# A change to a kernel

A Trainium2 kernel in Tile for eight cores. Each change is traced through the code before it is run; then its result is given, and at the end why.

## The inputs

From the reference program:

~~~python
kernel_name = 'mk_seq_preln_d1_jaxref_r2_464dff'
~~~

The reference program's inputs, by name, type and shape, before any split over the cores:

~~~text
L0_attn_x: bfloat16 [8, 1024, 512]
L0_attn_Wd_q_w: bfloat16 [512, 256]
L0_attn_Wd_q_b: bfloat16 [256]
L0_attn_Wu_q_w: bfloat16 [256, 512]
L0_attn_Wu_q_b: bfloat16 [512]
L0_attn_Wq_r_w: bfloat16 [256, 512]
L0_attn_Wq_r_b: bfloat16 [512]
L0_attn_Wk_r_w: bfloat16 [512, 512]
L0_attn_Wk_r_b: bfloat16 [512]
L0_attn_Wd_kv_w: bfloat16 [512, 256]
L0_attn_Wd_kv_b: bfloat16 [256]
L0_attn_Wu_k_w: bfloat16 [256, 512]
L0_attn_Wu_k_b: bfloat16 [512]
L0_attn_Wu_v_w: bfloat16 [256, 512]
L0_attn_Wu_v_b: bfloat16 [512]
L0_attn_Wo_w: bfloat16 [512, 512]
L0_attn_Wo_b: bfloat16 [512]
L0_ffn_W_r: bfloat16 [512, 512]
L0_ffn_W_k: bfloat16 [512, 512]
L0_ffn_W_v: bfloat16 [512, 512]
L0_ffn_mu_r: bfloat16 [512]
L0_ffn_mu_k: bfloat16 [512]
~~~

## The kernel

This version passes the check below.

~~~python
import numpy as np
from concourse import mybir
BF = mybir.dt.bfloat16
F16 = mybir.dt.float16
F32 = mybir.dt.float32
I32 = mybir.dt.int32
AF = mybir.ActivationFunctionType
OP = mybir.AluOpType
AX = mybir.AxisListType
S, D, H, DH = 1024, 512, 16, 32
NT = S // 128
SCALE = float(1.0 / np.sqrt(528.0))
EPS = 1e-5
ALPHA = 3.6
SQRT_MAGIC = 0x1FBD1DF5
CHUNKS = [(0, 256), (256, 256), (512, 256), (768, 128), (896, 128)]
GROUPS = [1, 2, 3, 0]
PERIOD = 4
def input_shard_spec():
    return {"L0_attn_x": (("core_a", "core_b", "hbm"), None, None)}
def _tables():
    pos = np.arange(S, dtype=np.float32)[:, None]
    ids = np.arange(D // 2, dtype=np.float32)
    theta = (np.float32(10000.0) ** (-2.0 * ids) / (D // 2)).astype(np.float32)
    r = pos * theta[None, :]
    cos, sin = np.cos(r).astype(np.float32), np.sin(r).astype(np.float32)
    tab = np.zeros((128, S), np.float32)
    for i in range(16):
        tab[2 * i] = cos[:, i] - 1.0
        tab[2 * i + 1] = cos[:, i] - 1.0
        tab[32 + 2 * i] = -sin[:, i]
        tab[32 + 2 * i + 1] = sin[:, i]
    tab[64:] = tab[:64]
    fold = np.zeros((128, 2, 128), np.float32)
    for i in range(32):
        for k in range(2):
            fold[64 * k + i, k, i] = 1.0
            fold[64 * k + 32 + i, k, i] = 1.0
    ind = np.zeros((128, 128), np.float32)
    for p in range(128):
        b = (p // 32) ^ 1
        ind[p, 32 * b:32 * b + 32] = ALPHA * ALPHA
    return tab, fold, ind, np.eye(128, dtype=np.float32)
def kernel(tc, ins, outs):
    nc = tc.nc
    out = outs[0]
    I = lambda n: ins["L0_attn_" + n]
    npdt = lambda d: mybir.dt.np(d)
    tab, fold, ind, eye = _tables()
    tab_d = nc.inline_tensor(tab, name="rope_tab")
    fold_d = nc.inline_tensor(fold.astype(npdt(F16)), name="fold_tab")
    eyeh_d = nc.inline_tensor(eye.astype(npdt(F16)), name="eye_h")
    eyeb_d = nc.inline_tensor(eye.astype(npdt(BF)), name="eye_b")
    ind_d = nc.inline_tensor(ind, name="ind_tab")
    with (
        tc.sbuf_pool(name="const", bufs=1) as cp,
        tc.sbuf_pool(name="act", bufs=1) as ap,
        tc.sbuf_pool(name="work", bufs=2) as wp,
        tc.sbuf_pool(name="pexp", bufs=7) as pexp,
        tc.psum_pool(name="pss", bufs=2) as pss,
        tc.psum_pool(name="psa", bufs=2) as psa,
        tc.psum_pool(name="psx", bufs=2) as psx,
    ):
        x_sb = ap.tile([128, NT, D], BF, name="x_sb")
        xv = I("x")[0].rearrange("(t p) d -> p t d", p=128)
        def xload(t, n):
            nc.sync.dma_start(out=x_sb[:, t:t + n, :], in_=xv[:, t:t + n, :])
        def cload(shape, dt, src, name, eng=None):
            t = cp.tile(shape, dt, name=name)
            (eng or nc.sync).dma_start(out=t[:], in_=src)
            return t
        def wload(name, kt, n, eng=None):
            return cload([128, kt, n], BF, I(name).rearrange("(k p) n -> p k n", p=128), "w_" + name, eng)
        def bload(ap_, n, name, eng=None):
            return cload([128, n], BF, ap_.rearrange("(k p) -> p k", p=128), "b_" + name, eng)
        def tload(src, kt, name, eng):
            w = cp.tile([128, kt, 512], BF, name=name)
            for k in range(kt):
                eng.dma_start_transpose(w[:, k, :], src[:, k * 128:(k + 1) * 128])
            return w
        xload(0, 2)
        wdkvT = tload(I("Wd_kv_w"), 2, "wdkvT", nc.scalar)
        eyeh = cload([128, 128], F16, eyeh_d[:, :], "eyeh")
        wukv = cp.tile([128, 4, 512], BF, name="wukv")
        wuk, wuv = wukv[:, 0:2, :], wukv[:, 2:4, :]
        nc.scalar.dma_start(out=wuk, in_=I("Wu_k_w").rearrange("(k p) n -> p k n", p=128))
        xload(2, 2)
        eyeb = cload([128, 128], BF, eyeb_d[:, :], "eyeb")
        wkr = cp.tile([128, 4, 512], BF, name="wkr")
        nc.scalar.dma_start(out=wkr[:], in_=I("Wk_r_w").rearrange("(k p) n -> p k n", p=128))
        xload(4, 2)
        wdq = wload("Wd_q_w", 4, 256, nc.scalar)
        b_dq = bload(I("Wd_q_b"), 2, "dq", nc.scalar)
        xload(6, 2)
        wuqr = cp.tile([128, 4, 512], BF, name="wuqr")
        wuq, wqr = wuqr[:, 0:2, :], wuqr[:, 2:4, :]
        nc.sync.dma_start(out=wuq, in_=I("Wu_q_w").rearrange("(k p) n -> p k n", p=128))
        nc.sync.dma_start(out=wqr, in_=I("Wq_r_w").rearrange("(k p) n -> p k n", p=128))
        indt = cload([128, 128], F32, ind_d[:, :], "indt")
        b_uq = bload(I("Wu_q_b"), 4, "uq")
        b_qr = bload(I("Wq_r_b"), 4, "qr")
        wdkv = wload("Wd_kv_w", 4, 256)
        nc.sync.dma_start(out=wuv, in_=I("Wu_v_w").rearrange("(k p) n -> p k n", p=128))
        b_dkv = bload(I("Wd_kv_b"), 2, "dkv")
        b_uv = bload(I("Wu_v_b"), 4, "uv")
        b_o = cload([1, 512], BF, I("Wo_b")[None, :], "b_o")
        wo = wload("Wo_w", 4, 512)
        tabt = cload([128, S], F32, tab_d[:, :], "tabt")
        foldt = cload([128, 2, 128], F16, fold_d[:, :, :], "foldt")
        rbt = {}
        for nm in ("Wq_r_b", "Wk_r_b"):
            rbt[nm] = cload([1, 32], BF, I(nm)[0:32][None, :], "rbt" + nm)
        mu_r = bload(ins["L0_ffn_mu_r"], 4, "mur")
        mu_k = bload(ins["L0_ffn_mu_k"], 4, "muk")
        mhalf = cp.tile([128, 8], F32, name="mhalf")
        nc.gpsimd.memset(mhalf[:], -0.5)
        tiny = cp.tile([128, 8], F32, name="tiny")
        nc.gpsimd.memset(tiny[:], 0.0)
        nc.scalar.activation(tiny[:], tiny[:], AF.Exp)
        q_aug = ap.tile([128, 8, S], F16, name="q_aug")
        k_aug = ap.tile([128, 8, S], F16, name="k_aug")
        neg2 = float(np.array([-1.0, -1.0], np.float16).view(np.float32)[0])
        def aug_init(g, eng):
            for a in range(2):
                r0 = 64 * a + 32
                eng.memset(q_aug[r0:r0 + 32, 2 * g:2 * g + 2, :].bitcast(F32), 0.0)
                eng.memset(k_aug[r0:r0 + 32, 2 * g:2 * g + 2, :].bitcast(F32), neg2)
        onerow = cp.tile([1, 512], F16, name="onerow")
        v_aug = ap.tile([128, NT, H, 33], F16, name="v_aug")
        xnT = ap.tile([128, 4, S], F16, name="xnT", tag="ev0")
        xb = x_sb[:].bitcast(F16)
        xn2T = ap.tile([128, 4, 16 + S], F16, name="xn2T")
        rcall = ap.tile([128, 128], F32, name="rcall")
        wqS = cp.tile([128, 2, 512], F16, name="wqS")
        ctall = ap.tile([128, 4, S], F16, name="ctall", tag="ev1")
        ctq, ckv = ctall[:, 0:2, :], ctall[:, 2:4, :]
        wkE = cp.tile([128, 4, 512], F16, name="wkE")
        scn = [0]
        def scratch(shape=(128, 512), dt=F32):
            scn[0] += 1
            pool, tag = ((pss, "sc"), (psx, "px"), (psx, "px"), (pss, "sc"), (psx, "px"), (psa, "av"))[scn[0] % 5]
            return pool.tile(list(shape), dt, name="scr", tag=tag)
        GA = GROUPS[0]
        def fold(g, pre=False):
            p = (scratch() if pre else misc()).rearrange("p (c n) -> p c n", c=4)
            cs = slice(g * 128, g * 128 + 128)
            for c in range(4):
                for j in range(2):
                    nc.tensor.matmul(p[:, c, :], wdkvT[:, j, c * 128:(c + 1) * 128], wuk[:, j, cs], start=(j == 0), stop=False)
                nc.tensor.matmul(p[:, c, :], eyeb[:], wkr[:, c, cs], start=False, stop=True)
            if pre:
                nc.scalar.copy(wkE[:, :, cs], p[:])
            else:
                nc.vector.tensor_copy(wkE[:, :, cs], p[:])
        mv = ap.tile([128, NT, 2], F32, name="mv")
        ve1 = ap.tile([128, NT], F32, name="ve1")
        rs1 = ap.tile([128, NT], F32, name="rs1")
        def ln_stats(t, n):
            for u in range(t, t + n):
                st = wp.tile([128, 6], F32, name="st")
                nc.vector.bn_stats(st[:], x_sb[:, u, :])
                nc.vector.bn_aggr(mv[:, u, :], st[:])
            nc.vector.tensor_scalar_add(ve1[:, t:t + n], mv[:, t:t + n, 1], EPS)
            nc.gpsimd.tensor_tensor(rs1[:, t:t + n], ve1[:, t:t + n], mhalf[:, 0:n], op=OP.pow)
        xns = {}
        def ln_x(t):
            xn = wp.tile([128, D], F16, name="xn", bufs=4)
            nc.vector.tensor_scalar(xn[:], x_sb[:, t, :], mv[:, t, 0:1], rs1[:, t:t + 1], op0=OP.subtract, op1=OP.mult)
            xns[t] = xn
        def ln_t(t):
            xn = xns[t]
            pt = scratch((128, 4, 128), F16)
            for c in range(4):
                nc.tensor.transpose(pt[:, c, :], xn[:, c * 128:(c + 1) * 128], eyeh[:])
            nc.scalar.copy(xnT[:, :, t * 128:(t + 1) * 128], pt[:])
        bqv = cp.tile([128, 4], F32, name="bqv")
        bdt = cp.tile([128, 4], F32, name="bdt")
        bdf = {"q": bdt[:, 0:2], "kv": bdt[:, 2:4]}
        def bias_prep():
            for cs in (slice(GA * 128, GA * 128 + 128), slice(0, GA * 128), slice(GA * 128 + 128, 512)):
                if cs.stop > cs.start:
                    nc.gpsimd.tensor_tensor(wqS[:, :, cs], wuq[:, :, cs], wqr[:, :, cs], op=OP.add)
        kst_t, qst_t, ind_t, mean_t, rope_t = {}, {}, {}, {}, {}
        tailst = {"on": False, "n": 0}
        def misc(dt=F32):
            if tailst["on"]:
                tailst["n"] += 1
                if tailst["n"] % 2:
                    return pss.tile([128, 512], dt, name="pxs", tag="sc")
            return psx.tile([128, 512], dt, name="px", tag="px")
        def evac(o, p):
            if tailst["on"]:
                nc.scalar.copy(o, p)
            else:
                nc.vector.tensor_copy(o, p)
        def ct_unit(kind, m, half, new=misc, pre=False):
            w, dst, b = (wdq, ctq, b_dq) if kind == "q" else (wdkv, ckv, b_dkv)
            cols = slice(half * 512, (half + 1) * 512)
            p = new()
            for c in range(4):
                nc.tensor.matmul(p[:], w[:, c, m * 128:(m + 1) * 128], xnT[:, c, cols], start=(c == 0), stop=(c == 3))
            if pre and m == 0:
                nc.scalar.activation(dst[:, m, cols], p[:], AF.Identity, bias=bdf[kind][:, m:m + 1])
            else:
                nc.vector.tensor_scalar_add(dst[:, m, cols], p[:], bdf[kind][:, m:m + 1])
        def slots(dst, g, half):
            cols = slice(half * 512, (half + 1) * 512)
            return [dst[64 * (j % 2):64 * (j % 2) + 32, 2 * g + j // 2, cols] for j in range(4)]
        def k_unit(g, half, new=misc, pre=False):
            p = new()
            cols = slice(half * 512, (half + 1) * 512)
            extra = rope_t.get(half) if g == 0 else None
            for c in range(4):
                nc.tensor.matmul(p[:], wkE[:, c, g * 128:(g + 1) * 128], xnT[:, c, cols], start=(c == 0), stop=(c == 3 and extra is None))
            if extra is not None:
                nc.tensor.matmul(p[:], foldt[:, 1, :], extra[:], start=False, stop=True)
            if half == 0:
                st = wp.tile([128, 6], F32, name="kst")
                nc.vector.bn_stats(st[:], p[:])
                kmv = wp.tile([128, 3], F32, name="kmv", bufs=4)
                nc.vector.bn_aggr(kmv[:, 0:2], st[:])
                iv = wp.tile([128, 128], BF, name="iv", bufs=4)
                nc.vector.tensor_scalar(iv[:], indt[:], kmv[:, 1:2], None, op0=OP.mult)
                ind_t[g], mean_t[g] = iv, kmv
                nc.vector.tensor_scalar(kmv[:, 2:3], kmv[:, 0:1], -1.0, None, op0=OP.mult)
            kmv = mean_t[g]
            ks = wp.tile([128, 512], F16, name="ks")
            if pre:
                nc.scalar.activation(ks[:], p[:], AF.Identity, bias=kmv[:, 2:3])
            else:
                nc.vector.tensor_scalar(ks[:], p[:], kmv[:, 0:1], None, op0=OP.subtract)
            def put():
                for j, d in enumerate(slots(k_aug, g, half)):
                    if pre:
                        nc.vector.tensor_copy(d, ks[32 * j:32 * j + 32, :])
                    else:
                        nc.sync.dma_start(out=d, in_=ks[32 * j:32 * j + 32, :])
            if pre == "late":
                return put
            put()
        def q_unit(g, half, new=misc, pre=False):
            p = new()
            cols = slice(half * 512, (half + 1) * 512)
            extra = rope_t.get(half) if g == 0 else None
            for c in range(2):
                nc.tensor.matmul(p[:], wqS[:, c, g * 128:(g + 1) * 128], ctq[:, c, cols], start=(c == 0), stop=(c == 1 and extra is None))
            if extra is not None:
                nc.tensor.matmul(p[:], foldt[:, 0, :], extra[:], start=False, stop=True)
            sq = wp.tile([128, 512], BF, name="sq", bufs=2)
            qst_t[(g, half)] = sq
            qs = wp.tile([128, 512], F16, name="qs")
            if pre:
                nc.scalar.activation(qs[:], p[:], AF.Identity, bias=bqv[:, g:g + 1])
            else:
                nc.vector.tensor_scalar_add(qs[:], p[:], bqv[:, g:g + 1])
            nc.vector.tensor_tensor(sq[:], qs[:], qs[:], op=OP.mult)
            for j, d in enumerate(slots(q_aug, g, half)):
                if pre:
                    nc.vector.tensor_copy(d, qs[32 * j:32 * j + 32, :])
                else:
                    nc.sync.dma_start(out=d, in_=qs[32 * j:32 * j + 32, :])
        def m_unit(g, half, new=misc, pre=False, c0=0, c1=512):
            p = new()
            cs = slice(c0, c1)
            nc.tensor.matmul(p[:, cs], ind_t[g][:], qst_t[(g, half)][:, cs], start=True, stop=True)
            y = wp.tile([128, 512], I32, name="my", bufs=1)
            nc.vector.tensor_scalar(y[:, cs], p[:, cs].bitcast(I32), 1, None, op0=OP.logical_shift_right)
            nc.vector.tensor_scalar(y[:, cs], y[:, cs], float(SQRT_MAGIC), None, op0=OP.add)
            mr = wp.tile([128, 512], F16, name="mr", bufs=2)
            nc.vector.tensor_scalar(mr[:, cs], y[:, cs].bitcast(F32), 60000.0, None, op0=OP.min)
            cols = slice(half * 512 + c0, half * 512 + c1)
            for j in range(4):
                a, b = j % 2, 32 * (j ^ 1)
                d = q_aug[64 * a + 32:64 * a + 33, 2 * g + j // 2, cols]
                if not pre:
                    nc.sync.dma_start(out=d, in_=mr[b:b + 1, cs])
                elif j < 2 and c0 == 0:
                    nc.scalar.copy(d, mr[b:b + 1, cs])
                else:
                    nc.vector.tensor_copy(d, mr[b:b + 1, cs])
        def v_unit(g, half, new=misc):
            p = new()
            for i in range(4):
                t = 4 * half + i
                for c in range(2):
                    nc.tensor.matmul(p[:, i * 128:(i + 1) * 128], ckv[:, c, t * 128:(t + 1) * 128], wuv[:, c, g * 128:(g + 1) * 128],
                                     start=(c == 0), stop=(c == 1))
            nc.vector.tensor_copy(v_aug[:, 4 * half:4 * half + 4, 4 * g:4 * g + 4, 0:32], p.rearrange("p (i h d) -> p i h d", i=4, d=32))
        wrs, wT = {}, {}
        def rope_setup():
            wk0 = cp.tile([128, 4, 64], F16, name="wk0")
            wq0 = cp.tile([128, 2, 64], F16, name="wq0")
            br = cp.tile([1, 128], F16, name="br_all")
            def spread(dst, src, o):
                nc.gpsimd.tensor_copy(dst[:, :, o:o + 32], src)
                sv = src.rearrange("p k (i e) -> p k i e", e=2)
                dv = dst[:, :, o + 32:o + 64].rearrange("p k (i e) -> p k i e", e=2)
                nc.gpsimd.tensor_copy(dv[:, :, :, 0:1], sv[:, :, :, 1:2])
                nc.gpsimd.tensor_copy(dv[:, :, :, 1:2], sv[:, :, :, 0:1])
            spread(wq0, wqr[:, :, 0:32], 0)
            spread(wk0, wkr[:, :, 0:32], 0)
            brv = br[:].rearrange("p (k n) -> p k n", k=1)
            spread(brv, rbt["Wq_r_b"][:].rearrange("p (k n) -> p k n", k=1), 0)
            spread(brv, rbt["Wk_r_b"][:].rearrange("p (k n) -> p k n", k=1), 64)
            wrs.update(k0=wk0, q0=wq0, b=br)
        def rope_unit(half):
            cols = slice(half * 512, (half + 1) * 512)
            p = misc()
            nc.tensor.matmul(p[:], wrs["b"][:], onerow[:], start=True, stop=False, skip_group_check=True)
            for c in range(2):
                nc.tensor.matmul(p[0:64, :], wrs["q0"][:, c, :], ctq[:, c, cols], start=False, stop=(c == 1), skip_group_check=True)
            for c in range(4):
                nc.tensor.matmul(p[64:128, :], wrs["k0"][:, c, :], xnT[:, c, cols], start=False, stop=(c == 3), skip_group_check=True)
            d = wp.tile([128, 512], F16, name="rd", bufs=2)
            nc.vector.tensor_tensor(d[:], p[:], tabt[:, cols], op=OP.mult)
            rope_t[half] = d
        def bias_unit2():
            bvb = wp.tile([128, 4, 128], F16, name="bvb", bufs=1)
            nc.vector.tensor_copy(bvb[:], b_uv[:].rearrange("p (m o) -> p m o", o=1).broadcast_to([128, 4, 128]))
            bo16 = wp.tile([1, 512], F16, name="bo16", bufs=1)
            nc.vector.tensor_copy(bo16[:], b_o[:])
            return bvb, bo16
        def bias_unit3(bvb, bo16):
            p = misc()
            for m in range(4):
                nc.tensor.matmul(p[:], bvb[:, m, :], wo[:, m, :], start=(m == 0), stop=False)
            nc.tensor.matmul(p[:], onerow[:, 0:128], bo16[:], start=False, stop=True)
            bb = wp.tile([128, 512], F32, name="bb", bufs=1)
            nc.vector.tensor_copy(bb[:], p[:])
            for t in range(NT):
                nc.gpsimd.tensor_tensor(xb[:, t, :], x_sb[:, t, :], bb[:], op=OP.add)
        pts, avp, o_t = {}, {}, {}
        def qk(key):
            ci, g, ti = key
            q0, qn = CHUNKS[ci]
            kpt = 512 // qn
            kb, pj = kpt * (ti // 2), ti % 2
            sc = pss.tile([128, 2, 512], F32, name="sc", tag="sc")
            for ki in range(kpt):
                kt = kb + ki
                for a in range(2):
                    r = slice(64 * a, 64 * a + 64)
                    nc.tensor.matmul(sc[:, a, ki * qn:(ki + 1) * qn], k_aug[r, 2 * g + pj, kt * 128:(kt + 1) * 128],
                                     q_aug[r, 2 * g + pj, q0:q0 + qn], start=True, stop=True)
            pe = pexp.tile([128, 2, 512], BF, name="pe")
            nc.scalar.activation(pe[:], sc[:], AF.Exp, scale=SCALE)
            pts[key] = pe
        def av(key):
            ci, g, ti = key
            q0, qn = CHUNKS[ci]
            kpt, nt = 512 // qn, qn // 128
            kb, pj = kpt * (ti // 2), ti % 2
            if ti == 0:
                avp[(ci, g)] = psa.tile([128, nt, 4, 33], F32, name="av", tag="av")
            acc = avp[(ci, g)]
            pe = pts.pop(key)
            for ki in range(kpt):
                kt = kb + ki
                for a in range(2):
                    j = 2 * pj + a
                    for u in range(nt):
                        first = kt == 0 and ti == 0 and a == 0 and u == 0 and ki == 0
                        nc.tensor.matmul(acc[:, u, j, :], pe[:, a, ki * qn + u * 128:ki * qn + (u + 1) * 128], v_aug[:, kt, 4 * g + j, :],
                                         start=first, stop=(kt == NT - 1), skip_group_check=True)
            if ti == 2 * (NT // kpt) - 1:
                if ci not in o_t:
                    o_t[ci] = wp.tile([128, nt, D], F16, name="o_t", bufs=3)
                base = (q0 // 128) * 16 + g * 4 * nt
                rc = rcall[:, base:base + 4 * nt].rearrange("p (u j) -> p u j", u=nt)
                nc.vector.reciprocal(rc, acc[:, :, :, 32])
                nc.vector.tensor_tensor(o_t[ci][:, :, g * 128:(g + 1) * 128].rearrange("p u (j d) -> p u j d", d=32), acc[:, :, :, 0:32],
                                        rc.rearrange("p u (j o) -> p u j o", o=1).broadcast_to([128, nt, 4, 32]), op=OP.mult)
                return (ci, g)
            return None
        def post(ci, tail=False):
            q0, qn = CHUNKS[ci]
            nt = qn // 128
            t0 = q0 // 128
            stt = {}
            ot = o_t[ci]
            units = []
            def oT_unit(u):
                pt = misc(F16).rearrange("p (c q) -> p c q", c=4)
                for c in range(4):
                    nc.tensor.transpose(pt[:, c, :], ot[:, u, c * 128:(c + 1) * 128], eyeh[:])
                o = wp.tile([128, 4, 128], F16, name="oT", bufs=3)
                evac(o[:], pt)
                stt[("oT", u)] = o
            def wo_unit(u):
                p = misc()
                o = stt[("oT", u)]
                for c in range(4):
                    nc.tensor.matmul(p[:], o[:, c, :], wo[:, c, :], start=(c == 0), stop=(c == 3))
                x1 = wp.tile([128, D], F32, name="x1", bufs=4)
                nc.vector.tensor_tensor(x1[:], p[:], xb[:, t0 + u, :], op=OP.add)
                stt[("x1", u)] = x1
                st = wp.tile([128, 6], F32, name="st")
                nc.vector.bn_stats(st[:], x1[:])
                mv2 = wp.tile([128, 2], F32, name="mv2")
                nc.vector.bn_aggr(mv2[:], st[:])
                ve = wp.tile([128, 1], F32, name="ve2")
                nc.vector.tensor_scalar_add(ve[:], mv2[:, 1:2], EPS)
                rs = wp.tile([128, 1], F32, name="rs2")
                nc.gpsimd.tensor_tensor(rs[:], ve[:], mhalf[:, 0:1], op=OP.pow)
                stt[("ln", u)] = (mv2, rs)
            def xn_unit(u):
                mv2, rs = stt[("ln", u)]
                x1 = stt[("x1", u)]
                xn = wp.tile([128, D], F16, name="xn", bufs=4)
                nc.vector.tensor_scalar(xn[:], x1[:], mv2[:, 0:1], rs[:], op0=OP.subtract, op1=OP.mult)
                stt[("xn", u)] = xn
            def xT_unit(u):
                pt = misc(F16).rearrange("p (c q) -> p c q", c=4)
                xn = stt[("xn", u)]
                for c in range(4):
                    nc.tensor.transpose(pt[:, c, :], xn[:, c * 128:(c + 1) * 128], eyeh[:])
                evac(xn2T[:, :, 16 + (t0 + u) * 128:16 + (t0 + u + 1) * 128], pt)
                if u == nt - 1:
                    mix()
            def mix():
                xc = xn2T[:, :, 16 + q0:16 + q0 + qn]
                xp = xn2T[:, :, 15 + q0:15 + q0 + qn]
                dd = wp.tile([128, 4, qn], F16, name="dd", tag="dd", bufs=1)
                nc.vector.tensor_tensor(dd[:], xc, xp, op=OP.subtract)
                xk = wp.tile([128, 4, qn], F16, name="xk", tag="xk", bufs=1)
                for c in range(4):
                    nc.vector.scalar_tensor_tensor(xk[:, c, :], dd[:, c, :], mu_k[:, c:c + 1], xn2T[:, c, 15 + q0:15 + q0 + qn], op0=OP.mult, op1=OP.add)
                xr = wp.tile([128, 4, qn], F16, name="xr", tag="xr", bufs=1)
                for c in range(4):
                    nc.vector.scalar_tensor_tensor(xr[:, c, :], dd[:, c, :], mu_r[:, c:c + 1], xn2T[:, c, 15 + q0:15 + q0 + qn], op0=OP.mult, op1=OP.add)
                stt["xk"], stt["xr"] = xk, xr
                stt["ka"] = wp.tile([128, 4, qn], BF, name="ka", tag="ka", bufs=1)
            mper = 512 // qn
            def k_u(i):
                p = misc()
                for mi in range(mper):
                    m = i * mper + mi
                    for c in range(4):
                        nc.tensor.matmul(p[:, mi * qn:(mi + 1) * qn], wT["W_k"][:, c, m * 128:(m + 1) * 128], stt["xk"][:, c, :],
                                         start=(c == 0), stop=(c == 3))
                kr = wp.tile([128, 512], BF, name="kr")
                if tailst["on"]:
                    nc.scalar.activation(kr[:], p[:], AF.Relu)
                else:
                    nc.vector.tensor_scalar_max(kr[:], p[:], 0.0)
                eng = nc.vector if tailst["on"] else nc.gpsimd
                eng.tensor_tensor(stt["ka"][:, i * mper:(i + 1) * mper, :].rearrange("p m q -> p (m q)"), kr[:], kr[:], op=OP.mult)
            def r_u(u):
                p = misc()
                for c in range(4):
                    nc.tensor.matmul(p[:], stt["xr"][:, c, u * 128:(u + 1) * 128], wT["W_r"][:, c, :], start=(c == 0), stop=(c == 3))
                th = wp.tile([128, 512], BF, name="th", bufs=3)
                nc.scalar.activation(th[:], p[:], AF.Tanh, scale=0.5)
                stt[("th", u)] = th
            def v_u(u):
                p = misc()
                for c in range(4):
                    nc.tensor.matmul(p[:], stt["ka"][:, c, u * 128:(u + 1) * 128], wT["W_v"][:, c, :], start=(c == 0), stop=(c == 3))
                w_ = wp.tile([128, 512], F32, name="w_", bufs=1)
                nc.vector.scalar_tensor_tensor(w_[:], stt[("th", u)][:], 1.0, p[:], op0=OP.add, op1=OP.mult)
                mine = wp.tile([128, D], BF, name="mine", bufs=4)
                nc.vector.scalar_tensor_tensor(mine[:], w_[:], 0.5, stt[("x1", u)][:], op0=OP.mult, op1=OP.add)
                send(u, mine)
            def send(u, mine):
                every = ap.tile([128, 8, D], BF, name="every", tag="ev%d" % ((sent[0] + 2) % 3))
                sent[0] += 1
                dst = every[:]
                with tc.collective(replica_groups=[list(range(8))], shared_outs=[dst], sems=1) as cc:
                    (recv,) = cc.sems
                    inc = cc.remote_dma_broadcast_einops(dst, mine[:], remote_sem=recv, repeat="R p f -> S p R f")
                    cc.wait_inc(recv, inc, acquire=[dst])
                nc.sync.dma_start(out=out.rearrange("r (t p) d -> p r t d", p=128)[:, :, t0 + u, :], in_=every[:])
            for u in range(nt):
                units.append((2 if u == 0 else 0, lambda u=u: oT_unit(u)))
            for u in range(nt):
                units.append((1 if u == 0 else 0, lambda u=u: wo_unit(u)))
            for u in range(nt):
                units.append((2 if u == 0 else 0, lambda u=u: xn_unit(u), 0))
            for u in range(nt):
                units.append((1 if u == 0 else 0, lambda u=u: xT_unit(u)))
            for i in range(4 // mper):
                units.append((2 if i == 0 else 0, lambda i=i: k_u(i)))
            for u in range(nt):
                units.append((0, lambda u=u: r_u(u)))
            for u in range(nt):
                units.append((1 if u == 0 else 0, lambda u=u: v_u(u)))
            return units
        def first_group():
            g = GROUPS[0]
            aug_init(g, nc.gpsimd)
            nc.gpsimd.memset(v_aug[:, :, :, 32:33], 1.0)
            ln_stats(0, 2)
            ln_stats(2, 2)
            fold(g, True)
            ln_x(0)
            ln_x(1)
            ln_t(0)
            ln_t(1)
            ln_stats(4, 2)
            ln_x(2)
            ln_x(3)
            ln_t(2)
            ln_t(3)
            ln_stats(6, 2)
            for t in range(4, 8):
                ln_x(t)
            nc.vector.tensor_copy(bdf["q"], b_dq[:])
            nc.vector.tensor_add(bqv[:], b_uq[:], b_qr[:])
            bias_prep()
            put_k = k_unit(g, 0, scratch, "late")
            ct_unit("q", 0, 0, scratch, True)
            ct_unit("q", 1, 0, scratch, True)
            ln_t(4)
            ln_t(5)
            put_k()
            nc.vector.tensor_copy(bdf["kv"], b_dkv[:])
            q_unit(g, 0, scratch, True)
            ln_t(6)
            ln_t(7)
            m_unit(g, 0, scratch, True, 0, 256)
            ct_unit("kv", 0, 0, scratch, True)
            ct_unit("kv", 1, 0, scratch, True)
            nc.gpsimd.memset(onerow[:], 1.0)
            nc.gpsimd.memset(xn2T[:, :, 0:16], 0.0)
            for gg in GROUPS[1:]:
                aug_init(gg, nc.gpsimd)
            rope_setup()
        def ffn_load():
            for nm in ("W_k", "W_r", "W_v"):
                w = cp.tile([128, 4, 512], BF, name="wT_" + nm)
                for k in range(4):
                    nc.sync.dma_start_transpose(w[:, k, :], ins["L0_ffn_" + nm][:, k * 128:(k + 1) * 128])
                wT[nm] = w
        order = []
        for g in GROUPS:
            order += [(0, g), (1, g)]
        for ci in range(2, len(CHUNKS)):
            order += [(ci, g) for g in GROUPS]
        keys = []
        for ci, g in order:
            kpt = 512 // CHUNKS[ci][1]
            keys += [(ci, g, ti) for ti in range(2 * (NT // kpt))]
        queues, slot, sent = [], [0], [0]
        def chain(units):
            queues.append({"u": list(units), "ready": slot[0]})
        held = {}
        need = {}
        high, low = [], []
        def mark(key, q):
            need[key] = (q, len(q))
        high += [(0, lambda: v_unit(GA, 0))]
        mark(("av", 0, GA, 0), high)
        high += [(0, lambda: k_unit(GA, 1, misc, True))]
        mark((0, GA, 4), high)
        high += [(0, lambda: m_unit(GA, 0, misc, True, 256, 512))]
        mark((1, GA, 0), high)
        high += [(0, lambda m=m: ct_unit("kv", m, 1)) for m in range(2)]
        high += [(0, lambda: v_unit(GA, 1))]
        mark(("av", 0, GA, 4), high)
        for g in GROUPS[1:]:
            if g == 0:
                high += [(0, lambda m=m: ct_unit("q", m, 1)) for m in range(2)]
                high += [(0, lambda: rope_unit(0)), (0, lambda: rope_unit(1))]
            high += [(0, lambda g=g: fold(g)), (0, lambda g=g: q_unit(g, 0)), (0, lambda g=g: k_unit(g, 0)),
                     (0, lambda g=g: k_unit(g, 1)), (0, lambda g=g: m_unit(g, 0))]
            mark((0, g, 0), high)
            high += [(0, lambda g=g: v_unit(g, 0)), (0, lambda g=g: v_unit(g, 1))]
            mark(("av", 0, g, 0), high)
            if g == GROUPS[1]:
                high += [(0, lambda: held.update(b=bias_unit2()) or bias_unit3(*held["b"]))]
        ffn_load()
        for i, g in enumerate(GROUPS):
            low += [(0, lambda g=g: q_unit(g, 1))]
            if i > 0:
                low += [(1, lambda g=GROUPS[i - 1]: m_unit(g, 1))]
                mark((2, GROUPS[i - 1], 0), low)
        low += [(1, lambda: m_unit(GROUPS[-1], 1))]
        mark((2, GROUPS[-1], 0), low)
        total = {id(high): len(high), id(low): len(low)}
        def force(key):
            if key in need:
                q, n = need[key]
                u = queues[0 if q is high else 1]["u"]
                while total[id(q)] - len(u) < n:
                    u.pop(0)[1]()
        chain(high)
        chain(low)
        def run_filler():
            s = slot[0]
            for qd in queues:
                while qd["u"] and len(qd["u"][0]) == 3 and s >= qd["ready"] + qd["u"][0][0]:
                    qd["u"].pop(0)[1]()
                    qd["ready"] = s
                if qd["u"] and len(qd["u"][0]) == 2 and s >= qd["ready"] + qd["u"][0][0]:
                    qd["u"].pop(0)[1]()
                    qd["ready"] = s + 1
                    return True
            return False
        E = mybir.EngineType
        with tc.manual_schedule(engines={E.PE, E.Activation, E.DVE, E.Pool}):
            first_group()
            done = set()
            def av_batch(ks):
                for k in ks:
                    force(("av",) + k)
                    fin = av(k)
                    if fin:
                        done.add(fin)
                        ci = fin[0]
                        if all((ci, g) in done for g in GROUPS):
                            chain(post(ci))
            prev, pos, credit = [], 0, 0.0
            while pos < len(keys):
                cur = keys[pos:pos + 2]
                credit = min(credit + (2.0 if pos < 16 else 1.6), 2.0)
                pos += 2
                for k in cur:
                    force(k)
                    qk(k)
                slot[0] += 1
                if credit >= 1.0 and run_filler():
                    credit -= 1.0
                av_batch(prev)
                slot[0] += 1
                if credit >= 1.0 and run_filler():
                    credit -= 1.0
                prev = cur
            av_batch(prev)
            tailst["on"] = True
            while any(qd["u"] for qd in queues):
                slot[0] += 1
                run_filler()
~~~

## The check

Each version is built for the chip and then run in the instruction-level simulator with its race detector on. The run must end, and the outputs must be finite and agree with the reference within bounds. A version can fail by a data race, a semaphore race, a deadlock, NaN or inf, wrong values, a read of memory that it has not written, or a refusal by the build. The simulator fills memory that was never written with NaN and refuses most reads of bytes that still belong to an earlier tile. Tile gives a tile its slot at its first write; tiles of one tag take their slots in the order in which the code first writes them, while other ready work may be reordered; a deadlock over slots is found when the kernel is built. The race detector takes semaphore waits and drains, with what follows from them, as order. Queue order serves between TensorE's matmuls and transposes, except in the row-tile case below; on another engine it does not order a compute instruction's write after an earlier compute instruction's read, whatever the distance. It also counts as data races, when nothing orders them, two engines on one PSUM bank and 32-partition quadrant, reads included; two matmuls from different row tiles of one tiling mode into one bank and quadrant; and two Pool instructions in which different Q7 cores both read or both write the same 16 partitions, the cores being counted from each operand's start partition. A wait on an engine's compute instruction covers its earlier compute instructions. Most reads of SBUF or PSUM bytes last written under another tensor's name are refused, padding included.

## Change 1, to the kernel above

~~~diff
--- before.py
+++ after.py
@@ -15,7 +15,8 @@
 SQRT_MAGIC = 0x1FBD1DF5
 CHUNKS = [(0, 256), (256, 256), (512, 256), (768, 128), (896, 128)]
 GROUPS = [1, 2, 3, 0]
-PERIOD = 4
+FL = 16
+RC_MAX, RC_MIN = -1e30, 1e-33
 def input_shard_spec():
     return {"L0_attn_x": (("core_a", "core_b", "hbm"), None, None)}
 def _tables():
@@ -112,6 +113,8 @@
             rbt[nm] = cload([1, 32], BF, I(nm)[0:32][None, :], "rbt" + nm)
         mu_r = bload(ins["L0_ffn_mu_r"], 4, "mur")
         mu_k = bload(ins["L0_ffn_mu_k"], 4, "muk")
+        onecol = cp.tile([128, 1], BF, name="onecol")
+        nc.gpsimd.memset(onecol[:], 1.0)
         mhalf = cp.tile([128, 8], F32, name="mhalf")
         nc.gpsimd.memset(mhalf[:], -0.5)
         tiny = cp.tile([128, 8], F32, name="tiny")
@@ -372,6 +375,65 @@
                                         rc.rearrange("p u (j o) -> p u j o", o=1).broadcast_to([128, nt, 4, 32]), op=OP.mult)
                 return (ci, g)
             return None
+        def range_flag():
+            hi = wp.tile([128, 1], F32, name="hi", bufs=1)
+            nc.vector.reduce_max(hi[:], rcall[:], axis=AX.X)
+            lo = wp.tile([128, 1], F32, name="lo", bufs=1)
+            nc.vector.tensor_reduce(lo[:], rcall[:], axis=AX.X, op=OP.min)
+            ok = wp.tile([128, 1], F32, name="ok", bufs=1)
+            nc.vector.tensor_scalar(ok[:], hi[:], RC_MAX, None, op0=OP.is_le)
+            ok2 = wp.tile([128, 1], F32, name="ok2", bufs=1)
+            nc.vector.tensor_scalar(ok2[:], lo[:], RC_MIN, None, op0=OP.is_ge)
+            both = wp.tile([128, 1], F32, name="both", bufs=1)
+            nc.vector.tensor_tensor(both[:], ok[:], ok2[:], op=OP.mult)
+            fl = wp.tile([128, FL], BF, name="fl", bufs=1)
+            nc.vector.tensor_scalar(fl[:], both[:].broadcast_to([128, FL]), -1.0, 1.0, op0=OP.mult, op1=OP.add)
+            held["flag"] = fl
+        def read_flag():
+            ev = held["every"]
+            f = wp.tile([128, 1], F32, name="fred", bufs=1)
+            nc.vector.reduce_max(f[:], ev[:, :, D], axis=AX.X)
+            fb = wp.tile([128, 1], BF, name="fredb", bufs=1)
+            nc.vector.tensor_copy(fb[:], f[:])
+            p = misc()
+            nc.tensor.matmul(p[0:1, 0:1], fb[:], onecol[:], start=True, stop=True)
+            fi = wp.tile([1, 1], I32, name="fi", bufs=1)
+            nc.vector.tensor_copy(fi[:], p[0:1, 0:1])
+            return nc.values_load(fi[0:1, 0:1], min_val=0, max_val=128)
+        def true_max():
+            mx = wp.tile([128, NT, H], F32, name="mx", bufs=1)
+            for h in range(H):
+                g, j = h // 4, h % 4
+                r = slice(64 * (j % 2), 64 * (j % 2) + 32)
+                sl = 2 * g + j // 2
+                for t in range(NT):
+                    sc = pss.tile([128, 2, 512], F32, name="scm", tag="sc")
+                    for half in range(2):
+                        nc.tensor.matmul(sc[:, half, :], q_aug[r, sl, t * 128:(t + 1) * 128], k_aug[r, sl, half * 512:(half + 1) * 512],
+                                         start=True, stop=True)
+                    nc.vector.reduce_max(mx[:, t, h:h + 1], sc[:].rearrange("p a b -> p (a b)"), axis=AX.X)
+            mh = wp.tile([128, NT, H], F16, name="mh", bufs=1)
+            nc.vector.tensor_scalar(mh[:], mx[:], 60000.0, -60000.0, op0=OP.min, op1=OP.max)
+            mt = wp.tile([16, S], F16, name="mt", bufs=1)
+            for t in range(NT):
+                pt = misc(F16)
+                nc.tensor.transpose(pt[0:16, 0:128], mh[:, t, :], eyeh[:])
+                nc.vector.tensor_copy(mt[:, t * 128:(t + 1) * 128], pt[0:16, 0:128])
+            for h in range(H):
+                g, j = h // 4, h % 4
+                r0 = 64 * (j % 2) + 32
+                nc.sync.dma_start(out=q_aug[r0:r0 + 1, 2 * g + j // 2, :], in_=mt[h:h + 1, :])
+        def safe_path():
+            held["safe"] = True
+            o_t.clear()
+            true_max()
+            for ci in range(len(CHUNKS)):
+                for g in GROUPS:
+                    for k in [k for k in keys if k[:2] == (ci, g)]:
+                        qk(k)
+                        av(k)
+                for u in post(ci):
+                    u[1]()
         def post(ci, tail=False):
             q0, qn = CHUNKS[ci]
             nt = qn // 128
@@ -430,6 +492,8 @@
                     nc.vector.scalar_tensor_tensor(xr[:, c, :], dd[:, c, :], mu_r[:, c:c + 1], xn2T[:, c, 15 + q0:15 + q0 + qn], op0=OP.mult, op1=OP.add)
                 stt["xk"], stt["xr"] = xk, xr
                 stt["ka"] = wp.tile([128, 4, qn], BF, name="ka", tag="ka", bufs=1)
+                if flagged(nt - 1):
+                    range_flag()
             mper = 512 // qn
             def k_u(i):
                 p = misc()
@@ -458,18 +522,25 @@
                     nc.tensor.matmul(p[:], stt["ka"][:, c, u * 128:(u + 1) * 128], wT["W_v"][:, c, :], start=(c == 0), stop=(c == 3))
                 w_ = wp.tile([128, 512], F32, name="w_", bufs=1)
                 nc.vector.scalar_tensor_tensor(w_[:], stt[("th", u)][:], 1.0, p[:], op0=OP.add, op1=OP.mult)
-                mine = wp.tile([128, D], BF, name="mine", bufs=4)
-                nc.vector.scalar_tensor_tensor(mine[:], w_[:], 0.5, stt[("x1", u)][:], op0=OP.mult, op1=OP.add)
+                mine = wp.tile([128, D + FL], BF, name="mine", bufs=3)
+                nc.vector.scalar_tensor_tensor(mine[:, 0:D], w_[:], 0.5, stt[("x1", u)][:], op0=OP.mult, op1=OP.add)
+                if flagged(u):
+                    nc.vector.tensor_copy(mine[:, D:D + FL], held["flag"][:])
                 send(u, mine)
+            def flagged(u):
+                return not held.get("safe") and ci == len(CHUNKS) - 1 and u == nt - 1
             def send(u, mine):
-                every = ap.tile([128, 8, D], BF, name="every", tag="ev%d" % ((sent[0] + 2) % 3))
+                n = D + FL if flagged(u) else D
+                every = ap.tile([128, 8, n], BF, name="every", tag="ev%d" % ((sent[0] + 2) % 3))
                 sent[0] += 1
                 dst = every[:]
+                if flagged(u):
+                    held["every"] = every
                 with tc.collective(replica_groups=[list(range(8))], shared_outs=[dst], sems=1) as cc:
                     (recv,) = cc.sems
-                    inc = cc.remote_dma_broadcast_einops(dst, mine[:], remote_sem=recv, repeat="R p f -> S p R f")
+                    inc = cc.remote_dma_broadcast_einops(dst, mine[:, 0:n], remote_sem=recv, repeat="R p f -> S p R f")
                     cc.wait_inc(recv, inc, acquire=[dst])
-                nc.sync.dma_start(out=out.rearrange("r (t p) d -> p r t d", p=128)[:, :, t0 + u, :], in_=every[:])
+                nc.sync.dma_start(out=out.rearrange("r (t p) d -> p r t d", p=128)[:, :, t0 + u, :], in_=every[:, :, 0:D])
             for u in range(nt):
                 units.append((2 if u == 0 else 0, lambda u=u: oT_unit(u)))
             for u in range(nt):
@@ -630,3 +701,6 @@
             while any(qd["u"] for qd in queues):
                 slot[0] += 1
                 run_filler()
+        flag = read_flag()
+        with tc.If(flag != 0):
+            safe_path()
~~~

### Trace

1. The diff in order.
 - Constants: `PERIOD` goes; `FL = 16`, `RC_MAX = -1e30` and `RC_MIN = 1e-33` arrive.
 - `onecol`: a [128,1] BF tile in `cp`, set to 1.0 by Pool.
 - `range_flag`: DVE work on `rcall`, tiles `hi, lo, ok, ok2, both, fl`.
 - `read_flag`: column D of the last `every`, one matmul through `misc()`, `fi`, a register load.
 - `true_max`: `pss` tag "sc", tiles `mx, mh, mt`, DMA into row 64a+32 of `q_aug`.
 - `safe_path`: reruns `qk`, `av` and `post` for all chunks.
 - `mix`, `v_u`, `send`: the flag is made, appended to `mine` (528 wide, 3 buffers) and sent in `every` of width 528 for one send.
 - End: `read_flag`, then `tc.If(flag != 0)`.

2. `PERIOD`: no remaining printed line uses it. `AX` was already defined, and `AX.X` now uses it.

3. Which way does the branch go? `rcall` holds reciprocals of sums of exponentials, thus positive. `ok = hi <= -1e30` is 0.0 in every partition, `both` is 0 and `fl = 0*-1+1 = 1`. The fallback is therefore always taken. Both paths produce the output, so this is a forced run of the fallback and the fallback must be correct.

4. Is `rcall` complete when `range_flag` reads it? `base=(q0//128)*16+g*4*nt`: chunk 0 fills columns 0–31, chunk 1 32–63, chunk 2 64–95, chunk 3 96–111, chunk 4 112–127. `post(4)` is chained only after all four groups of chunk 4, and the keys place chunk 4 last. All 128 columns are written. `flagged` is defined after `mix` in `post`, but is called only when a unit runs.

5. The flagged send. Chunk sizes give eight sends, `sent` 0..7. Only ci=4, u=0 is flagged: sent=7, tag (7+2)%3 = 0, "ev0". `mine[:,0:512]` and `mine[:,512:528]` are both written before `mine[:,0:528]` is sent. Elsewhere n=512, so the unwritten tail stays unread. The output DMA takes `every[:,:,0:D]`. The flag column arrives inside `dst`, covered by `acquire=[dst]`.

6. Do all cores agree? `reduce_max(f, ev[:,:,D])` covers all eight ranks, so each core gets 1 in each partition. The matmul has `fb` [128,1] and `onecol` [128,1], giving 128.0 at `p[0:1,0:1]`. `fi` is 128, inside `max_val=128`. Every core enters the branch, so no peer is left waiting in its collectives. `fb` and `onecol` are BF in SBUF, and DVE reads the PSUM value: legal.

7. Space, in bytes per partition. `cp`: 50,144 before, plus `onecol` 32 = 50,176. `act`: 82,944, with ev0 growing from 8192 to 8448, = 83,200. `work`: 58,816; `mine` goes from 4×1024 to 3×1056 (−928); nine small tiles add 288; `mx` 512, `mh` 256, `mt` 2048: 60,992. `pexp`: 14,336. Sum 208,704. The Trainium skill gives about 208 KiB usable on SBUF, 212,992. About 4 KB remain. PSUM: `scm` is two banks, as "sc" already is, and the total stays 4+2+2 = 8 banks.

8. Can three `mine` buffers stall the in-order DVE? Send s needs send s−3's buffer. Send s−3 needs its `every` slot, freed by output DMA s−6. Neither needs a later DVE instruction, so there is no cycle.

9. `true_max` by hand. h=0: rows 0–31, slot 0. h=1: rows 64–95, slot 0. h=15: g=3, j=3, rows 64–95, slot 7. This matches `slots`. Each matmul is K=32, M=128, N=512, one bank per half. Row 32 or 96, the old subtractor, is outside `r`, so `mx` is the unshifted maximum. t=0, h=0 and t=7, h=15 write `mx[:,0,0]` and `mx[:,7,15]`; all 128 columns are filled before `mh`.

10. Do different row tiles meet in one bank, h=0 at rows 0 and h=1 at rows 64? Each score pair takes a new "sc" slot; two slots exist. Reuse waits for the `reduce_max` of the earlier tile, which itself waits for its matmuls. The Trainium skill's PSUM page counts different row tiles in one bank as a collision only when concurrent, and this chain separates them. In `qk`, a=0 and a=1 write different banks.

11. Transposes: `mh[:,t,:]` is [128,16] F16, giving `pt[0:16,0:128]` F16, an even dense run. `mt[h]` is 1024 halves, sent to `q_aug[r0:r0+1, slot, :]`. In `k_aug`, rows 32–63 of each half are −1 and `q_aug`'s other padding rows are 0, so the score becomes q·k − max. Half rounding of the maximum is a small relative error that cancels in numerator and denominator. `q_aug` is a tracked tile: the DMA waits for earlier matmul reads, and `qk` waits for the DMA.

12. Do the rerun inputs survive? `q_aug`, `k_aug`, `v_aug`, `xb`, `wo`, `xn2T` and `wT` have their own tags and are not overwritten by others. xnT and ctall gave way to `every`, and the fallback reads neither. `o_t.clear()` forces new `o_t` tiles. `mix` for chunk ci reads column 15+q0, rewritten by chunk ci−1 just before; column 15 stays 0.

13. The accumulators now run outside `manual_schedule`. Could reordering put a matmul without `start` ahead of the bank's first? All matmuls of ti=0 share one `pe`, the start one is first in code and performs the tile's slot-taking first write. Later `ti` write the same bank of the same tile, where Tile gives two TensorE instructions queue order in the order of the code. Order holds.

14. Sends in the branch start at sent=8: tags ev1, ev2, ev0. The first ev0 reuse (sent=10) follows release of the flagged tile, after its DMA and `read_flag`. DRAM rows are rewritten by the later sends' output DMAs, which Tile orders behind the first-path DMAs to the same rows. Unit order in `safe_path` creates each `stt` entry before its use; `nt` ≤ 2 fits `x1` 4, `th` 3 and `mine` 3.

15. Weighing: no certain fault emerges. The riskiest new accesses are the collectives inside `tc.If`, closed by the flag shared through `ev[:,:,D]`, and the `q_aug` row rewrite, closed by tile tracking. The printed lines do not show the builder's treatment of `values_load` and of a collective in a branch. The forecast is a pass through the forced fallback, with a builder refusal as the main residual risk.

Verdict before the run: it passes the check (chance of passing: 66 in 100).

### Result

The version passed the check.

## Why change 1 passed

A near version deadlocked:

~~~text
concourse.bass_interp.DeadlockException: Deadlock detected!
Tile o_t_2748 (needed by I-2750, InstTensorTensor from kernel.py::374) is waiting for a slot of tag 'o_t' (without tag= or offset=, a tile's tag is its name) of pool 'work' (bufs=3); all of that tag's slots are held by o_t_2105, o_t_652, o_t_881.
If the tiles on a line above must be live at the same time, raise bufs= for their tag or give some of them another tag.
Core 0, ins I-2757, InstTensorTensor from kernel.py::456 deadlocked waiting for instruction I-2750, InstTensorTensor from kernel.py::374 to start in instruction I-2757
[cut]
~~~

From that version to this one:

~~~diff
--- before.py
+++ after.py
@@ -426,4 +426,5 @@
         def safe_path():
             held["safe"] = True
+            o_t.clear()
             true_max()
             for ci in range(len(CHUNKS)):
~~~

The place most likely to break was the `o_t` dictionary shared by both paths. `av` makes a tile only under `if ci not in o_t`, and the pool gives tag `o_t` `bufs=3`, while `CHUNKS` has five entries. On the fast path a chunk's tile is last read in `oT_unit`, so its slot returns before chunk 3 needs one. `o_t.clear()` keeps that true: the fallback's `av` finds an empty dictionary, makes new tiles, and no fast-path `o_t` tile gains a later accessor.

Without that line the fallback writes and reads the first tiles again. A tile is released only after all its accessors, so the first three stay held until code that follows the fourth. The near version's message matches: `o_t_2748`, the fourth tile (likely chunk 3), waits while `o_t_652`, `o_t_881` and `o_t_2105` hold all slots. I-2750 is the normalising multiply in `av`; I-2757, by its line the `x1` add in `wo_unit`, likely stands behind it on the Vector engine. Tile found this while building, so no program existed to run.

The deciding rule, that release waits for every accessor and a tag has `bufs` slots, comes from Tile's release rule and the message.

The collectives in the branch hold no engine through `cc.wait_inc`; later accesses of `every` wait.

On a chip. No chip run of this version is shown, and a pass in the simulator leaves that open.

The trace in hindsight. The forecast was right, but its account misses the deciding risk. Step 12 has the right line, "`o_t.clear()` forces new `o_t` tiles", yet never asks what happens to the three slots without it.

Step 8 is false in part: "Send s−3 needs its `every` slot, freed by output DMA s−6" holds from s = 6 on. For s = 4 and 5, sends 1 and 2 take `ev0` and `ev1` from `xnT` and `ctall`, freed by those tiles' readers; send 0 takes the unused `ev2`.

The space sum in step 7 recounts to 208,704 bytes. Step 15 left `values_load` and the collective in a branch open; the pass settles that both build and run in the simulator.

To carry over. When a fallback re-runs code that caches tiles in a dictionary, check that the cache is emptied first: a reused tile keeps its slot until the fallback's last access, and a pass with more tiles than `bufs` then blocks.
